# A change to a kernel

A Trainium2 kernel in raw Bass. Each change is traced through the code before it is run; then its result is given, and at the end why.

## The inputs

From the reference program:

~~~python
kernel_name = 'mk_conv_attn_hybrid_d2_conv_nchw128_r4_6133c3'
~~~

The reference program's inputs, by name, type and shape:

~~~text
x: float32 [16, 32, 56, 56]
L0_conv_w2: float32 [32, 32, 1, 3]
L0_conv_p6w: float32 [1, 32, 7, 1]
L0_conv_w7: float32 [32, 1, 1, 5]
L0_conv_w8: float32 [32, 1, 5, 5]
L0_conv_p9w: float32 [1, 1, 7, 32]
L1_attn_Wq: float32 [32, 32]
L1_attn_bq: float32 [32]
L1_attn_Wk: float32 [32, 32]
L1_attn_bk: float32 [32]
L1_attn_Wv: float32 [32, 32]
L1_attn_bv: float32 [32]
L1_ffn_router_w: float32 [32, 8]
L1_ffn_router_b: float32 [8]
L1_ffn_expert_w: float32 [8, 32, 32]
L1_ffn_expert_b: float32 [8, 32]
~~~

## The kernel

This version passes the check below. Parts that the changes do not touch are left out, as marked.

~~~python
import math
from contextlib import ExitStack
from typing import NamedTuple
import numpy as np
import concourse.bass as bass
from concourse import mybir
F32 = mybir.dt.float32
F16 = mybir.dt.float16
ALU = mybir.AluOpType
ACT = mybir.ActivationFunctionType
AX = mybir.AxisListType
N, C, H, W = 16, 32, 56, 56
# ... lines 13 to 17 left out
NT = T // TILE
# ... lines 19 to 118 left out
def prepare(nc, x, wts, scr):
    with ExitStack() as ctx:
# ... lines 121 to 180 left out
        psT = ps("psT", [P, 2, 512])
        psG = ps("psG", [P, 512])
        psQ = ps("psQ", [P, 3, 512])
        names = ("w_in w_zero w_dve w_pe x_in xi_used t2_zero xp_ready stat_var stat_std conv3_full conv5_full "
                 "q_full t2_ready t_full t_free gram_done lhs10_ready x1_ready tok_out tk_in tm_cen tm_sq tm_var "
                 "tm_std taps_done gram_out gram_sum xh_ready y_high res_ready res_out val_ready val_out y16_ready k_full ks_ready ks_out u_hi "
                 "u_ready us_out order")
        (w_in, w_zero, w_dve, w_pe, x_in, xi_used, t2_zero, xp_ready, stat_var, stat_std, conv3_full, conv5_full,
         q_full, t2_ready, t_full, t_free, gram_done, lhs10_ready, x1_ready, tok_out, tk_in, tm_cen, tm_sq,
# ... lines 190 to 199 left out
        TSETS = G * NT + NT
# ... lines 201 to 213 left out
        def yrows(ap, row, col, rows=TR):
            a = row * YW + col
            return ap[..., a:a + rows * YW].rearrange("p (r w) -> p r w", w=YW)[:, :, 0:W]
        @block.sync
        def _(sp):
            def load(g):
                sp.dma_start(XI, x_g[bass.ds(g, 1)].rearrange("a p t -> (a p) t")).then_inc(x_in, 16)
            load(0)
            for dst, name in ((ident, "ident"), (ident16, "ident16"), (eye4, "eye4"), (w8s, "w8s"), (w8e, "w8e"),
                              (w7e, "w7e")):
                sp.dma_start(dst[:], wts[name]).then_inc(w_in, 16)
            sp.dma_start(p6[:], wts["p6"]).then_inc(w_in, 16)
            sp.dma_start(p9[:].rearrange("p a c -> p (a c)"), wts["p9"]).then_inc(w_in, 16)
            sp.wait_ge(w_zero, 1)
            sp.dma_start(lhs2[0:C, 0, :], wts["w2t"][0]).then_inc(w_in, 16)
            sp.dma_start(lhs2[C:2 * C, 0, :], wts["w2t"][2]).then_inc(w_in, 16)
            sp.dma_start(lhs2[0:C, 1, :], wts["w2t"][1]).then_inc(w_in, 16)
            sp.dma_start(wqk[1:C, :, :], wts["wqk"][1:C, :].rearrange("p (a c) -> p a c", a=2)).then_inc(w_in, 16)
            sp.dma_start(wqk[0:1, :, :], wts["bqk"].rearrange("p (a c) -> p a c", a=2)).then_inc(w_in, 16)
            sp.dma_start(wqk0[1:C, :, :], wts["wqk"][0:1, :].broadcast_to([C - 1, 2 * C]).rearrange(
                "p (a c) -> p a c", a=2)).then_inc(w_in, 16)
            def fill_stacks(g, h):
                a, z = (0, XS_CUT) if h == 0 else (XS_CUT, XS_LEN)
                for n, s in STRIP_ORDER:
                    sp.dma_start(XS[C * s:C * s + C, n, a:z],
                                 Xp[C * n:C * n + C, 2 * s + a:2 * s + z]).then_inc(xs_in[h], 16)
            def fill_stacks2(g, h):
                a, z = (0, YS_CUT) if h == 0 else (YS_CUT, YS_LEN)
                sp.wait_ge(t2_ready, g * NT + (3 if h == 0 else NT))
                for n, s in STRIP_ORDER:
                    sp.dma_start(T2S[C * s:C * s + C, n, a:z],
                                 T2[C * n:C * n + C, YW * s + a:YW * s + z]).then_inc(t2s_in[h], 16)
            def store_keys(m, n, z):
                r = m * G + n
                sp.wait_ge(ks_ready, (r + 1) * KSETS)
                sp.dma_start(image("ks", r), z.KS).then_inc(ks_out, 16)
            def store_queries(m, n, z):
                r = m * G + n
                sp.wait_ge(u_ready, (r + 1) * QSETS)
                sp.dma_start(image("us", r), z.US).then_inc(us_out, 16)
            def store_stacks(m, n, z):
                store_keys(m, n, z)
                store_queries(m, n, z)
            def step(g, new, old, more):
                m = g - 1
                if old and not new:
                    for n in range(G):
                        store_stacks(m, n, own[n])
                    return
                if old:
                    sp.wait_ge(conv5_full, g * NT)
                    fill_stacks(g, 1)
                    fill_stacks2(g, 0)
                    store_stacks(m, 0, first[0])
                    sp.wait_ge(tok_out, m * 16 + 16)
                else:
                    sp.wait_ge(xp_ready, 1)
                    fill_stacks(0, 0)
                    fill_stacks(0, 1)
                    fill_stacks2(0, 0)
                fill_stacks2(g, 1)
                if old:
                    store_keys(m, 1, first[1])
                if more:
                    sp.wait_ge(gram_done, (g + 1) * 2 * G)
                    load(g + 1)
                if old:
                    store_queries(m, 1, first[1])
                    store_stacks(m, 2, first[2])
                if more:
                    sp.wait_ge(xp_ready, g + 2)
                    sp.wait_ge(conv5_full, g * NT + 4)
                    fill_stacks(g + 1, 0)
                if old:
                    store_stacks(m, 3, first[3])
            steps(step)
            for done in (res_out, val_out, ks_out, us_out):
                sp.wait_ge(done, N * 16)
        @block.tensor
        def _(pe):
# ... lines 294 to 299 stand in the diff
                    for n in range(G):
                        last = nc.tensor.matmul(psA[C * n:C * n + C, i % 2, 0:TILE], lhs2[:, j, :],
                                                xrows(XS[:, n], XTOP + TR * i, XLEFT - 1 + j),
                                                start=(j == 0), stop=(j == 1))
                last.then_inc(conv3_full, 1)
# ... lines 305 to 311 stand in the diff
                        last = nc.tensor.transpose(psT[0:GR, u % 2, q * P:(q + 1) * P], XS[:, n, a:a + GR], ident[:])
                    last.then_inc(t_full, 1)
            def correlate(g, n, h):
                place = (h * G + n) % 2
                pe.wait_ge(t_free, g * TSETS + turned_set(n, h, HALVES[h][-1]) + 1)
                for i in range(G * len(HALVES[h])):
                    q = i % G
                    last = nc.tensor.matmul(psG[C * q:C * q + C, n * P:(n + 1) * P], TT[0:GR, place, i, 0:C],
                                            TT[0:GR, place, i, :], start=(h == 0 and n == 0 and i < G),
                                            stop=(h == 1 and n == G - 1 and i >= G * (len(HALVES[h]) - 1)))
                    if i == G * len(HALVES[h]) - 1:
                        last.then_inc(gram_done, 1)
            def conv5(g, i, taps=range(7), beside=()):
                if i >= 2 and taps[0] == 0:
                    pe.wait_ge(x1_ready, g * NT + i - 1)
                for j in taps:
                    if j == 5 and i in (0, 2):
                        pe.wait_ge(t2s_in[i // 2], (g + 1) * STRIPS)
                    for n in range(G):
                        o = psA[C * n:C * n + C, (NT + i) % 2, 0:TILE]
                        if j < 5:
                            w, v = lhs8[:, j, :], xrows(XS[:, n], TR * i + 2 * j, 2)
                        else:
                            w, v = lhs10[:, j - 5, n, :], yrows(T2S[:, n], TR * i + YTOP * (6 - j), YLEFT)
                        last = nc.tensor.matmul(o, w, v, start=(j == 0), stop=(j == 6))
                    if j == 6:
                        last.then_inc(conv5_full, 1)
                    if j - taps[0] < len(beside):
                        part, *args = beside[j - taps[0]]
                        part(*args)
            def mix(g):
                for i in range(2):
                    pe.wait_ge(gram_out, g * 2 + i + 1)
                    nc.tensor.matmul(psT[:, i], adder[:], (gsb, gT)[i][:], start=True, stop=True).then_inc(gram_sum, 1)
            def turn_output(g):
                pe.wait_ge(x1_ready, g * NT + NT)
                for k in range(NT):
                    u = G * NT + k
                    pe.wait_ge(t_free, g * TSETS + u - 1)
                    for q in range(min(G, NC - G * k)):
                        a = (G * k + q) * P
                        last = nc.tensor.transpose(psT[:, u % 2, q * P:(q + 1) * P], X1[:, a:a + P], ident[:])
                    last.then_inc(t_full, 1)
            def turn_keys(m, n, s, z):
                r = m * G + n
                if s == 0:
                    pe.wait_ge(y16_ready, r + 1)
                if r >= 1:
                    pe.wait_ge(u_ready, r * QSETS - 2 + s)
                o = psQ[:, s % 3].bitcast(F16)
                for q in range(min(8, JC - 8 * s)):
                    j = 8 * s + q
                    last = nc.tensor.transpose(o[:, q * P:(q + 1) * P], z.Y16[:, j * P:(j + 1) * P], ident16[:])
                last.then_inc(k_full, 1)
            def queries(m, n, i, z):
                r = m * G + n
                if i == 0:
                    pe.wait_ge(ks_ready, (r + 1) * KSETS)
                    if r >= 1:
                        pe.wait_ge(u_ready, r * QSETS)
                elif i == 3:
                    pe.wait_ge(u_ready, r * QSETS + 1)
                o, k = psQ[:, (KSETS + i) % 3, 0:QTILE], z.KS[:, i * QTILE:(i + 1) * QTILE]
                nc.tensor.matmul(o, mhi[:], k, start=True, stop=False)
                nc.tensor.matmul(o, mlo[:], k, start=False, stop=True).then_inc(q_full, 1)
            def step(g, new, old, more):
                m = g - 1
                def keys_of(n):
                    return [(turn_keys, m, n, s, first[n]) for s in range(KSETS)] if old else []
                def queries_of(n):
                    return [(queries, m, n, i, first[n]) for i in range(QSETS)] if old else []
                def run(parts):
                    for part, *args in parts:
                        part(*args)
                if not new:
                    for n in range(G):
                        for s in range(KSETS):
                            turn_keys(m, n, s, own[n])
# ... lines 390 to 397 stand in the diff
                turn_stack(g, 2, 0)
                correlate(g, 1, 0)
                turn_stack(g, 3, 0)
                correlate(g, 2, 0)
                run(keys_of(0))
                correlate(g, 3, 0)
                for i in range(3, NT):
                    conv3(g, i)
                    run(queries_of(0)[i - 3:i - 2])
                turn_stack(g, 0, 1)
                turn_stack(g, 1, 1)
                correlate(g, 0, 1)
                turn_stack(g, 2, 1)
                correlate(g, 1, 1)
                run(keys_of(1))
                turn_stack(g, 3, 1)
                correlate(g, 2, 1)
                run(queries_of(1)[0:2])
                correlate(g, 3, 1)
                run(queries_of(1)[2:4])
                pe.wait_ge(t2_ready, g * NT + NT)
                conv5(g, 0, range(0, 2))
                mix(g)
                conv5(g, 0, range(2, 5))
                conv5(g, 1, range(0, 5))
                pe.wait_ge(lhs10_ready, g + 1)
                for i in range(2):
                    conv5(g, i, range(5, 7))
                between = {2: keys_of(2), 3: queries_of(2)}
                for i in range(2, NT - 1):
# ... lines 428 to 434 stand in the diff
            pe.wait_ge(w_dve, 2)
            steps(step)
        @block.scalar
        def _(act):
            def to_t2(g, i):
                if i == 0:
                    act.wait_ge(t2_zero, 1)
                    if g > 0:
                        act.wait_ge(taps_done, g)
                        for h in range(2):
                            act.wait_ge(t2s_in[h], g * STRIPS)
                act.wait_ge(conv3_full, g * NT + i + 1)
                nc.scalar.activation(yrows(T2[:], YTOP + TR * i, YLEFT),
                                     psA[:, i % 2, 0:TILE].rearrange("p (r w) -> p r w", w=W),
                                     ACT.Copy).then_inc(t2_ready, 1)
            def turned(g, n, h, part=slice(None)):
                place = (h * G + n) % 2
                if h * G + n >= 2:
                    act.wait_ge(gram_done, g * 2 * G + h * G + n - 1)
                else:
                    act.wait_ge(xi_used, g + 1)
                for k in HALVES[h][part]:
                    u = turned_set(n, h, k)
                    a = G * (k - HALVES[h][0])
                    act.wait_ge(t_full, g * TSETS + u + 1)
                    nc.scalar.activation(TT[0:GR, place, a:a + G, :], psT[0:GR, u % 2].rearrange("p (q s) -> p q s", q=G),
                                         ACT.Copy).then_inc(t_free, 1)
            def squares(m, n, z):
                if n >= 1 and z is first[n]:
                    act.wait_ge(ks_out, m * G * 16 + n * 16)
                act.wait_ge(tm_cen, m * G + n + 1)
                nc.scalar.activation(z.SQ, z.XH, ACT.Square).then_inc(tm_sq, 1)
            def deviations(m, n):
                act.wait_ge(tm_var, m * G + n + 1)
                nc.scalar.activation(lrs[:], lvar[:], ACT.Sqrt).then_inc(tm_std, 1)
            def high_parts(m, n, z):
                r = m * G + n
                if r >= 1 and z is first[n]:
                    act.wait_ge(k_full, r * KSETS)
                act.wait_ge(xh_ready, r + 1)
                nc.scalar.activation(z.Y[:, :, :, 0, :], z.XR, ACT.Copy).then_inc(y_high, 1)
            def keys(m, n, z):
                for s in range(KSETS):
                    a = 8 * s * P
                    w = min(8 * P, TQ - a)
                    act.wait_ge(k_full, (m * G + n) * KSETS + s + 1)
                    nc.scalar.activation(z.KS[:, a:a + w], psQ[:, s % 3].bitcast(F16)[:, 0:w], ACT.Copy).then_inc(ks_ready, 1)
            def query_high(m, n, tiles, z):
                if n >= 1 and z is first[n]:
                    act.wait_ge(us_out, m * G * 16 + n * 16)
                for i in tiles:
                    act.wait_ge(q_full, (m * G + n) * QSETS + i + 1)
                    nc.scalar.activation(z.US[:, i * QTILE:(i + 1) * QTILE], psQ[:, (KSETS + i) % 3, 0:QTILE],
                                         ACT.Copy).then_inc(u_hi, 1)
            def step(g, new, old, more):
                m = g - 1
                if old and not new:
                    def images(part, *ns):
                        for n in ns:
                            part(m, n, own[n])
                    def root(n):
                        deviations(m, n)
                    def queries_high(n):
                        query_high(m, n, range(QSETS), own[n])
                    images(squares, 0, 1)
                    root(0)
                    images(high_parts, 0)
                    images(squares, 2)
                    root(1)
                    images(keys, 0)
                    images(high_parts, 1)
                    images(squares, 3)
                    root(2)
                    queries_high(0)
                    images(high_parts, 2)
                    images(keys, 1)
                    root(3)
                    queries_high(1)
                    images(high_parts, 3)
                    images(keys, 2)
                    queries_high(2)
                    images(keys, 3)
                    queries_high(3)
                    return
                if old:
# ... lines 520 to 527 stand in the diff
                if old:
                    deviations(m, 0)
                turned(g, 1, 0)
                if old:
                    high_parts(m, 0, first[0])
                turned(g, 2, 0)
                turned(g, 3, 0)
                if old:
                    keys(m, 0, first[0])
                for i in range(3, NT):
                    to_t2(g, i)
                    if old:
                        query_high(m, 0, (i - 3,), first[0])
                turned(g, 0, 1, slice(0, 2))
                if old:
                    squares(m, 1, first[1])
                turned(g, 0, 1, slice(2, None))
                turned(g, 1, 1, slice(0, 2))
                if old:
                    deviations(m, 1)
                turned(g, 1, 1, slice(2, None))
                if old:
                    high_parts(m, 1, first[1])
                turned(g, 2, 1)
                if old:
                    keys(m, 1, first[1])
                turned(g, 3, 1)
                if old:
                    query_high(m, 1, range(QSETS), first[1])
                    squares(m, 2, first[2])
                    deviations(m, 2)
                    high_parts(m, 2, first[2])
                if more:
                    act.wait_ge(stat_var, g + 2)
                    nc.scalar.activation(rs[:], var[:], ACT.Sqrt).then_inc(stat_std, 1)
                if old:
                    keys(m, 2, first[2])
                    query_high(m, 2, range(QSETS), first[2])
                    squares(m, 3, first[3])
# ... lines 567 to 573 stand in the diff
                    u = G * NT + k
                    q = min(G, NC - G * k)
                    act.wait_ge(t_full, g * TSETS + u + 1)
                    v = psT[:, u % 2, 0:q * P].rearrange("p (q n c) -> p n q c", n=G, c=C)
                    nc.scalar.activation(TK[:, :, G * k:G * k + q, :], v[:, 0:2], ACT.Copy)
                    nc.scalar.activation(TM[:, :, G * k:G * k + q, :], v[:, 2:G], ACT.Copy).then_inc(t_free, 1)
                if old:
                    act.wait_ge(ks_out, m * G * 16 + G * 16)
                    act.wait_ge(us_out, m * G * 16 + G * 16)
            act.wait_ge(stat_var, 1)
            nc.scalar.activation(rs[:], var[:], ACT.Sqrt).then_inc(stat_std, 1)
            steps(step)
        @block.gpsimd
        def _(pool):
            def store_tokens(m, n, z, more):
                r = m * G + n
                pool.wait_ge(res_ready, r + 1)
                pool.dma_start(image("res", r), z.TK.rearrange("p k c -> p (k c)")).then_inc(res_out, 16)
                pool.wait_ge(val_ready, r + 1)
                pool.dma_start(image("val", r), z.XH.rearrange("p k c -> p (k c)")).then_inc(val_out, 16)
                if n < 2 and more:
                    if n == 0:
                        pool.wait_ge(tok_out, m * 16 + 16)
                    pool.wait_ge(res_out, m * G * 16 + (n + 1) * 16)
                    pool.dma_start(TK[:, n].rearrange("p k c -> p (k c)"), image("tokens", r + 2)).then_inc(tk_in, 16)
            def step(g, new, old, more):
                if old:
                    for n in range(G):
                        pool.wait_ge(xh_ready, (g - 1) * G + n + 1)
                        z = first[n] if new else own[n]
                        nc.gpsimd.tensor_tensor(z.TK, z.TK, z.XH, ALU.add).then_inc(res_ready, 1)
                        store_tokens(g - 1, n, z, new)
            steps(step)
        @block.vector
        def _(dve):
            added = [0]
            done = [0]
            base = [0]
            def mark(ins):
                done[0] += 1
                return ins.then_inc(order, 1)
            def settled():
                dve.wait_ge(order, base[0] + done[0])
            def link(ins):
                mark(ins)
                settled()
            nc.vector.memset(lhs2[:], 0.0)
            nc.vector.memset(wqk[:], 0.0)
            nc.vector.memset(wqk0[:], 0.0).then_inc(w_zero, 1)
            nc.vector.memset(Xp[:], 0.0)
            nc.vector.memset(T2[:], 0.0).then_inc(t2_zero, 1)
            nc.vector.memset(X1[:, T:NC * P], 0.0)
            nc.vector.memset(lhs10[:], 0.0).then_inc(w_zero, 1)
            dve.wait_ge(w_zero, 2)
            dve.wait_ge(w_in, 16 * NW)
            for s in range(G):
                nc.vector.tensor_copy(adder[:, C * s:C * s + C], eye4[:])
            for i in range(5):
                nc.vector.tensor_scalar(lhs8[:, i, :], eye4[:], w8s[:, i:i + 1], None, ALU.mult)
            nc.vector.tensor_scalar(w7d[:], eye4[0:C], w7e[0:C, 2:3], None, ALU.mult)
            for i in range(2):
                link(nc.vector.tensor_scalar(p69[:, i, :], p9[:, i, :], p6[:, i:i + 1],
                                             -1.0 / math.sqrt(H * W * C * 7), ALU.mult, ALU.mult))
            link(nc.vector.tensor_tensor(wqk[:], wqk[:], wqk0[:], ALU.subtract))
            for i in range(2):
                link(nc.vector.transpose(wqkT[:, i, :], wqk[:, i, :]))
            for i in range(2):
                for s in range(G):
                    last = nc.vector.tensor_copy(wqkT4[:, i, s, :], wqkT[:, i, :])
            last.then_inc(w_dve, 1)
            dve.wait_ge(w_pe, 1)
            link(nc.vector.tensor_scalar(mfull[:], psG[:, 0:P], 1.0 / math.sqrt(C), None, ALU.mult))
            link(nc.vector.tensor_copy(mhi[:], mfull[:]))
            link(nc.vector.tensor_tensor(mlo[:], mfull[:], mhi[:], ALU.subtract))
            for w in (mhi, mlo):
                for h in range(2):
                    for q in range(2):
                        a = (2 * q + 1 - h) * C
                        link(nc.vector.memset(w[P // 2 * h:P // 2 * h + P // 2, a:a + C], 0.0))
                    link(nc.vector.memset(w[P // 2 * h + C:P // 2 * h + C + 1, :], 0.0))
# ... lines 654 to 679 left out
            def centre(m, n, z):
                lsum = lsums[n % 2]
                if n < 2 or z is not first[n]:
                    dve.wait_ge(t_free, m * TSETS + TSETS)
# ... lines 684 to 712 left out
            def taps_row(rows):
                dve.wait_ge(x1_ready, added[0])
# ... lines 715 to 739 left out
            def step(g, new, old, more):
# ... lines 741 to 744 left out
                def add(tiles):
                    for i in tiles:
                        dve.wait_ge(conv5_full, g * NT + i + 1)
                        v = X1[:, i * TILE:(i + 1) * TILE]
                        nc.vector.tensor_tensor(v, psA[:, (NT + i) % 2, 0:TILE], v, ALU.add).then_inc(x1_ready, 1)
# ... lines 750 to 771 left out
                if new:
                    dve.wait_ge(xp_ready, g + 1)
                    if old:
                        dve.wait_ge(t_full, g * TSETS)
# ... lines 776 to 808 left out
                if more:
# ... lines 810 to 814 left out
                if more:
                    statistics(g + 1, range(4, NT))
                add((1,))
                if more:
# ... lines 819 to 837 left out
                if more:
# ... lines 839 to 1268 left out
def finish(nc, scr, out, fin):
    with ExitStack() as ctx:
# ... lines 1271 to 1346 left out
        def _(pe):
# ... lines 1348 to 1398 left out
            def step(n, c, r):
# ... lines 1400 to 1403 left out
                more = n + 1 < N
                def ahead(chunks):
                    if more:
# ... lines 1407 to 1651 left out
~~~

## The check

Each version is built for the chip and then run in the instruction-level simulator with its race detector on. The run must end, and the outputs must be finite and agree with the reference within bounds. A version can fail by a data race, a semaphore race, a deadlock, NaN or inf, wrong values, a read of memory that it has not written, or a refusal by the build. The simulator fills memory that was never written with NaN and refuses most reads of bytes that still belong to an earlier tile.

## Change 1, to the kernel above

~~~diff
--- before.py
+++ after.py
@@ -294,6 +294,8 @@
             def conv3(g, i):
                 if i in (0, 3):
                     pe.wait_ge(xs_in[i // 3], (g + 1) * STRIPS)
+                if i < 2 and g > 0:
+                    pe.wait_ge(x1_ready, g * NT - 1 + i)
                 if i >= 2:
                     pe.wait_ge(t2_ready, g * NT + i - 1)
                 for j in range(2):
@@ -305,7 +307,7 @@
             def turn_stack(g, n, h):
                 for k in HALVES[h]:
                     u = turned_set(n, h, k)
-                    if u >= 2:
+                    if u >= 2 or g > 0:
                         pe.wait_ge(t_free, g * TSETS + u - 1)
                     for q in range(G):
                         a = (XTOP + 2 * (G * k + q)) * XW
@@ -390,8 +392,9 @@
                         for i in range(QSETS):
                             queries(m, n, i, own[n])
                     return
-                for i in range(3):
-                    conv3(g, i)
+                if not old:
+                    for i in range(3):
+                        conv3(g, i)
                 turn_stack(g, 0, 0)
                 turn_stack(g, 1, 0)
                 correlate(g, 0, 0)
@@ -428,7 +431,12 @@
                     conv5(g, i, beside=between.get(i, ()))
                 conv5(g, NT - 1, range(0, 4))
                 conv5(g, NT - 1, range(4, 7), keys_of(3))
+                if more:
+                    conv3(g + 1, 0)
                 run(queries_of(3))
+                if more:
+                    conv3(g + 1, 1)
+                    conv3(g + 1, 2)
                 turn_output(g)
             pe.wait_ge(w_dve, 1)
             nc.tensor.matmul(psG[:, 0:P], wqkT4[:, 0], wqkT4[:, 1], start=True, stop=True).then_inc(w_pe, 1)
@@ -520,8 +528,9 @@
                     act.wait_ge(t_free, g * TSETS)
                     act.dma_start(tok_g[bass.ds(m, 1), :, 2:G].rearrange("a p n f -> (a p) n f"),
                                   TM.rearrange("p n k c -> p n (k c)")).then_inc(tok_out, 16)
-                for i in range(3):
-                    to_t2(g, i)
+                if not old:
+                    for i in range(3):
+                        to_t2(g, i)
                 if old:
                     squares(m, 0, first[0])
                 turned(g, 0, 0)
@@ -567,7 +576,14 @@
                     deviations(m, 3)
                     high_parts(m, 3, first[3])
                     keys(m, 3, first[3])
+                if more:
+                    to_t2(g + 1, 0)
+                if old:
                     query_high(m, 3, range(QSETS), first[3])
+                if more:
+                    to_t2(g + 1, 1)
+                    to_t2(g + 1, 2)
+                if old:
                     act.wait_ge(res_out, m * G * 16 + G * 16)
                 act.wait_ge(conv5_full, g * NT + NT)
                 for k in range(NT):
~~~

### Trace

1. Hunks in order.
 - conv3: for `i < 2 and g > 0` adds `pe.wait_ge(x1_ready, g * NT - 1 + i)`; touches psA banks 0 and 1.
 - turn_stack: guard becomes `u >= 2 or g > 0` for `pe.wait_ge(t_free, g * TSETS + u - 1)`; touches psT banks 0 and 1.
 - PE step, head: conv3(g, 0..2) only `if not old`.
 - PE step, tail: conv3(g + 1, 0) before queries_of(3), then conv3(g + 1, 1) and (g + 1, 2), all before turn_output(g); touches XS, psA, xs_in, conv3_full.
 - ACT step, head: to_t2(g, 0..2) only `if not old`.
 - ACT step, tail: to_t2(g + 1, 0), query_high(m, 3), to_t2(g + 1, 1) and (g + 1, 2), before the output copies of psT; touches T2, t2_ready, taps_done, t2s_in.

2. Constants. Line 18 gives `NT = T // TILE`, with H = W = 56. The X1 memset runs over `T:NC * P`, and T = 3136 gives NC = 25. turn_output uses `min(G, NC - G * k)` for k below NT: NT = 7 gives 4,4,4,4,4,4,1, while NT = 8 would give a negative count. With N = 16 in four groups and C = 32 on 128 partitions, G = 4. So NT = 7, and `TSETS = G * NT + NT` = 35, an odd number.

3. psA, hunk 1. Does conv3(g + 1, 0) overwrite a bank not yet drained? conv5 tile i goes to bank (7 + i) % 2: tile 5 to bank 0, tile 6 to bank 1. conv3(1, 0) writes bank 0 and waits x1_ready >= 7 - 1 + 0 = 6, which the add of tile 5 reaches. conv3(1, 1) writes bank 1 and waits x1_ready >= 7, the add of tile 6. For g = 3 the values are 20 and 21, the same tiles of group 2. conv3(1, 2) reuses bank 0 under `pe.wait_ge(t2_ready, g * NT + i - 1)`, 8 for g = 1, so to_t2(1, 0) has read it. Each bank has its drain, so psA is covered.

4. XS, hunk 4. conv3(1, 0) waits `xs_in[0]` >= 2 * STRIPS. SP issues fill_stacks(g + 1, 0) after `xp_ready, g + 2` and `conv5_full, g * NT + 4`, both inside step g. SP reaches it before store_stacks(m, 3), so it needs nothing from queries_of(3) on SP. conv3(g + 1, 2) stays below the i == 3 wait for the second half. Where DVE increments xp_ready is in lines left out.

5. T2, hunk 6. to_t2(1, 0) waits `taps_done, g` with g = 1, and `t2s_in[h], g * STRIPS` for both halves. So the T2S copies of group 0 have landed before T2 is rewritten, and DVE's reads are announced by taps_done, whose increment is left out. The waits moved with the function and keep their values.

6. Cycle between PE and ACT at the tail. PE: keys_of(3), conv3(g + 1, 0), queries_of(3), conv3(g + 1, 1), conv3(g + 1, 2), turn_output. ACT: keys(m, 3), to_t2(g + 1, 0), query_high(m, 3), to_t2(g + 1, 1), to_t2(g + 1, 2), output copies. Each ACT item is fed by a PE item earlier in PE's list, and conv3(g + 1, 2) needs only t2_ready from to_t2(g + 1, 0). The printed part has no cycle between the two; DVE's order of add(5) against its low parts of image 3 is not printed. In step 0 there is no old image, so that question does not arise there.

7. psT, hunks 2, 3 and 5. The removed head gave PE a chain: conv3(g, 2) waited t2_ready >= g * NT + 1, incremented by to_t2(g, 0), which sat on ACT after all the output copies of group g - 1. The skill page on PSUM says the ScalarE queue is strict FIFO, so that increment implied the copies were over. Now to_t2(g + 1, 0..2) stand before those copies, and conv3(g + 1, 0..2) before turn_output(g). The old chain is gone, and only the widened t_free wait replaces it. Is its value right?

8. Count by hand. t_free rises by one per set. Group 0 uses sets 0..27 for the stacks and 28..34 for the outputs (`u = G * NT + k`). The bank is `u % 2` with u local to the group: set 33 (k = 5) uses bank 1, set 34 (k = 6) uses bank 0.
 Group 1 begins with turn_stack(1, 0, 0), whose first set is u = 0: the old `if u >= 2` guard and the count-based waits require numbering in issue order from 0, though the body of turned_set is left out. Set 0 uses bank 0 again, since 35 is odd and the local parity restarts.
 Its wait is t_free >= 1 * 35 + 0 - 1 = 34, which says sets 0..33 of group 0 are free. Bank 0's last user is set 34, and its release makes t_free 35. The wait is one short.
 For u = 1 the wait is 35; bank 1 was last used by set 33, so that one is covered. At u = 2 the wait is 36, set 0 of group 1, also right. Only u = 0 is short, at g = 1, 2 and 3 alike (34, 69, 104 where 35, 70, 105 would be the release).

9. Does anything else order set 34's reads before set 0's writes? PE's path from turn_output(0) runs: for k = 6, `pe.wait_ge(t_free, g * TSETS + u - 1)` = 33, one transpose into psT[:, 0, 0:128], t_full to 35. The step ends; in step 1 `old` is true, so the conv3 loop is skipped, and the next PE instruction is the wait for 34 followed by
 `nc.tensor.transpose(psT[0:GR, u % 2, q * P:(q + 1) * P], ...)` with u = 0. No other PE wait lies between. On ACT, set 33's second copy raises t_free to 34; only then does ACT run the copies for k = 6:
 `nc.scalar.activation(TK[...], v[:, 0:2], ACT.Copy)` and `nc.scalar.activation(TM[...], v[:, 2:G], ACT.Copy).then_inc(t_free, 1)`, together reading psT[:, 0, 0:128]. The increment that frees PE therefore fires just before those reads start. PE writes partitions 0..GR-1, columns 0..127 of the same bank while ACT reads them, with no semaphore between.

10. What that costs. The skill page on PSUM says a TensorE write and a ScalarE read on one bank and quadrant at once raise a PSUM collision, and that the hardware does not arbitrate. Even without a collision, the last token chunk in TK and TM could take transposed stack data. A race detector needs only the missing order, present on every schedule.

11. Remaining places. conv3(g + 1, 1) starts its group in bank 1 after tile 6 has been added, closed in step 3. No new tile is allocated, and operand kinds are unchanged.

12. Weighing. The psA and XS waits hold, and T2's waits are kept. The psT wait is one increment short because the parity restarts after an odd 35 sets. That is met at the passage from group 0 to group 1. A hang or wrong values would need unseen lines or come later. The forecast is an unordered PE write against ACT reads of psT bank 0.

Verdict before the run: it fails with a data race (chance of passing: 4 in 100).

### Result

The version failed with a data race.

~~~text
PsumBankConflict: PSUM bank conflict (core 0): PE WRITE(psT) and the earlier Activation READ(psT) both use PSUM bank 2, partitions 0-31, and nothing orders them: the earlier instruction is Activation instruction #54 and engine PE is only synchronized with Activation instructions through #52.
Prior Instruction I-3235 : ACT Activation out=[dt.float32@sb_stacks2_set+2148:[[14176, 128], [800, 2], [1, 32]]] in=[dt.float32@psT_set+64:[[1024, 128], [1, 64]], 0, 1, 0] func=ActivationFunctionType.Copy  update:S[t_free]++1
Current Instruction I-1016 :  PE Matmult wait:S[t_free]>=34 out=[dt.float32@psT_set:[[1024, 124], [1, 128]]] in=[dt.float32@sb_ident_set:[[128, 128], [1, 128]], dt.float32@sb_stacks_set+248:[[15896, 128], [1, 124]]] start_tensor_calc=True stop_tensor_calc=True is_transpose=True tile_size=(128, 128) tile_position=(0, 0) 
~~~

## Trying a fix

Steps 8 and 9 found it: `wait:S[t_free]>=34` is the first transpose of group 1, and Activation #54 is the `TM` copy of set 34, beyond the #52 covered. Set 0 needs 35, so the offset must not fall below zero.

~~~diff
--- before.py
+++ after.py
@@ -309,5 +309,5 @@
                     u = turned_set(n, h, k)
                     if u >= 2 or g > 0:
-                        pe.wait_ge(t_free, g * TSETS + u - 1)
+                        pe.wait_ge(t_free, g * TSETS + max(u - 1, 0))
                     for q in range(G):
                         a = (XTOP + 2 * (G * k + q)) * XW
~~~

Set 0 of group 1 now waits for 35, which the `TM` copy of set 34 raises after its read; groups 2 and 3 wait for 70 and 105. All other sets keep their values. That copy needs only the transpose PE issued before, so the wait adds no printed cycle. The remaining risk is a fault in the moved conv3 and to_t2 calls against left-out DVE lines, hidden so far. Chance of passing: 85 in 100.

The patched version passed the check.

The run confirms that a wait for 35, 70 and 105 at set 0 removes the race and that the moved calls build, end and agree in the simulator; the patched version was not run on a chip. The patch cures the fault with only the order needed: the wait of set 1 was already that high. The forecast said that the `TM` copy needs only the transpose PE issued before. That leaves out that ACT reaches it only past the wait for `conv5_full` and, where there is an old group, the wait for `res_out`; `res_out` rests partly on left-out DVE lines, and the run, which ended, shows no deadlock there. No printed line shows another place to mend.

## Why change 1 failed

TensorE may write to a PSUM bank and quadrant only when every earlier read there by another engine is ordered before the write, and the last such read must be found across the group boundary. The rule comes from the message and from the Trainium skill's page on PSUM, so a run on a chip could go wrong too; none was made. Before the change, `conv3(g, 2)` waited for `to_t2(g, 0)`, queued on ACT behind the output copies.

The trace in hindsight. The forecast was right. Step 8 decided it, step 9 showed that no other PE wait intervenes, and step 7 named the lost protection; these deciding steps hold. The premise that the first stack set is numbered 0 leaned on the omitted body of `turned_set`; the wait value in the message confirms it. Steps 4, 5 and 6 left the DVE side (`xp_ready`, `taps_done`, the order of add(5)) open as unprinted; the patched version, with these parts unchanged, settles them for the simulator. Step 3's psA waits also stand in the patched version.

To carry over. When moving work removes an incidental wait between loop rounds, recompute the replacement wait at the round boundary: with two banks chosen by a round-local index and an odd number of sets per round, the first set reuses the bank of the last set, so a "two sets ago" count is one short.
